# A change to a kernel

A Trainium2 kernel in Tile for eight cores. Each change is traced through the code before it is run; then its result is given, and at the end why.

## The inputs

From the reference program:

~~~python
kernel_name = 'mk_adj_preln_d1_adj_r2_c908dc'
_drawn_inputs = setup_float32
def setup_float32(seed: int=0):
    np.random.seed(seed)
    _w = jnp.asarray
    def _rec_inputs():
        import jax
        import jax.numpy as jnp
        _gk = jax.random.key(0)
        x = -8.776e-05 + 1 * jax.random.normal(jax.random.fold_in(_gk, 1), (10000, 128), jnp.float32)
        _a = jax.random.bernoulli(jax.random.fold_in(_gk, 2), 0.0002, (10000, 10000))
        _a = jnp.logical_or(_a, jnp.eye(10000, dtype=bool))
        _af = _a.astype(jnp.float32)
        _af = _af * jax.random.uniform(jax.random.fold_in(_gk, 3), (10000, 10000), jnp.float32, 0.05, 1)
        adj = _af
        return (x, adj)
    x, adj = _rec_inputs()
    def _L0_gnn_setup():
        import jax, jax.numpy as jnp
        import numpy as np
        N_USER = 10000
        N_ITEM = 10000
        HID = 128
        key = jax.random.key(0)
        k1, k2, k3, k4, k5, k6, k7 = jax.random.split(key, 7)
        scale = 1.0 / np.sqrt(HID)
        return {'user_feat': jax.random.normal(k1, (N_USER, HID), dtype=jnp.float32), 'item_feat': jax.random.normal(k2, (N_ITEM, HID), dtype=jnp.float32), 'adj': jax.random.uniform(k3, (N_USER, N_ITEM), dtype=jnp.float32), 'W_item': jax.random.uniform(k4, (HID, HID), dtype=jnp.float32, minval=-scale, maxval=scale), 'b_item': jax.random.uniform(k5, (HID,), dtype=jnp.float32, minval=-scale, maxval=scale), 'W_user': jax.random.uniform(k6, (HID, HID), dtype=jnp.float32, minval=-scale, maxval=scale), 'b_user': jax.random.uniform(k7, (HID,), dtype=jnp.float32, minval=-scale, maxval=scale)}
    _L0_gnn_all = _L0_gnn_setup()
    _L0_gnn_in = {k: v for k, v in _L0_gnn_all.items() if k in ('item_feat', 'W_item', 'b_item', 'W_user', 'b_user')}
    del _L0_gnn_all
    return {'x': x, 'adj': adj, 'L0_gnn_item_feat': _L0_gnn_in['item_feat'], 'L0_gnn_W_item': _L0_gnn_in['W_item'], 'L0_gnn_b_item': _L0_gnn_in['b_item'], 'L0_gnn_W_user': _L0_gnn_in['W_user'], 'L0_gnn_b_user': _L0_gnn_in['b_user']}
def setup_float32(seed=0):
    import zlib
    import numpy as np
    out = dict(_drawn_inputs(seed))
    spreads = {}
    factors = {}
    for name, (base, spread) in spreads.items():
        noise = np.random.default_rng([zlib.crc32(name.encode()), seed]).standard_normal(out[name].shape)
        drawn = base * np.exp(spread * noise) if base else spread * noise
        out[name] = jnp.asarray(drawn.astype(out[name].dtype))
    for name, factor in factors.items():
        out[name] = (out[name] * factor).astype(out[name].dtype)
    return out
def setup_inputs():
    return {k: jnp.asarray(v).astype(jnp.bfloat16) for k, v in setup_float32(0).items()}
~~~

## The kernel

This version passes the check below.

~~~python
from concourse import bass, mybir, masks
from concourse.libnrt import CoreAddress, get_dma_mask_from_physical
from concourse.replica_groups import logical_to_physical_core_id
BF = mybir.dt.bfloat16
F32 = mybir.dt.float32
U32 = mybir.dt.uint32
AF = mybir.ActivationFunctionType
OP = mybir.AluOpType
E = mybir.EngineType
GROUP = [list(range(8))]
P = 128
R0 = 1152
R = 1264
NT = 10
NNAT = 6
LAST_SPLIT = [(20, 30), (30, 36), (36, 40)]
def input_shard_spec():
    return {"L0_gnn_item_feat": (("core_b", "hbm"), None)}
def peer(arm, rank):
    phys = logical_to_physical_core_id(arm.logical - arm.logical % 8 + rank, arm.node_id_4)
    to = CoreAddress.from_physical(phys)
    same = phys == arm.pa.phys
    return to, (0xFFFF if same else get_dma_mask_from_physical(arm.pa.phys, phys))
def kernel(tc, ins, outs):
    nc = tc.nc
    adj, x, out = ins["adj"], ins["x"], outs[0]
    feat = ins["L0_gnn_item_feat"]
    pid = nc.sync.partition_id()
    with (
        tc.sbuf_pool(name="const", bufs=1) as cp,
        tc.sbuf_pool(name="tr", bufs=6) as trp,
        tc.psum_pool(name="ps", bufs=2) as psp,
        tc.psum_pool(name="pso", bufs=4) as pso,
        tc.manual_schedule(engines={E.SP, E.DVE, E.Activation, E.PE}),
    ):
        fl = cp.tile([P, 10, 2 * P], BF, name="fl")
        wi = cp.tile([P, P], BF, name="wi")
        wu = cp.tile([P, P], BF, name="wu")
        bias = cp.tile([P, P], BF, name="bias")
        bi = cp.tile([P, P], BF, name="bi")
        ident = cp.tile([P, P], BF, name="ident")
        ones = cp.tile([P, P], BF, name="ones")
        eps = cp.tile([P, 1], F32, name="eps")
        xs = cp.tile([P, NT, P], BF, name="xs")
        natl = [cp.tile([P, 4, 64 * (b - a)], BF, name=f"natl{a}") for a, b in LAST_SPLIT]
        nat = [cp.tile([P, 4, 1280], BF, name=f"nat{i}") for i in range(NNAT)]
        nc.scalar.dma_start(out=wi[:], in_=ins["L0_gnn_W_item"][:, :])
        nc.sync.dma_start(out=fl[:, 0:5, :], in_=feat[0:1280, :].rearrange("(q p e) f -> p q (e f)", p=P, e=2))
        nc.sync.dma_start(out=fl[:, 5:9, :], in_=feat[1280:2304, :].rearrange("(q p e) f -> p q (e f)", p=P, e=2))
        masks.make_identity(nc, ident[:])
        nc.vector.memset(eps[:], 1e-5)
        warm = cp.tile([P, 1], F32, name="warm")
        nc.scalar.activation(warm[:], eps[:], AF.Sqrt)
        nc.vector.memset(fl[96:128, 9, :], 0.0)
        nc.vector.memset(bias[:], 0.0)
        nc.vector.memset(ones[:], 0.0)
        nc.vector.memset(ones[0:1, :], 1.0)
        nc.vector.memset(xs[:, 8:10, :], 0.0)
        nc.sync.dma_start(out=fl[0:98, 9, :], in_=feat[2304:2500, :].rearrange("(p e) f -> p (e f)", e=2))
        nc.scalar.dma_start(out=bi[:], in_=ins["L0_gnn_b_item"][:].rearrange("(o f) -> o f", o=1).broadcast_to([P, P]))
        nc.gpsimd.dma_start(out=bias[0:1, :], in_=ins["L0_gnn_b_user"][:].rearrange("(o f) -> o f", o=1))
        nc.gpsimd.dma_start(out=wu[:], in_=ins["L0_gnn_W_user"][:, :])
        pid_a = nc.scalar.partition_id()
        def first_row(eng, p):
            return nc.s_assert_within(eng.snap(R * p - (R - R0) * ((p + 7) // 8)), 0, 10000 - R,
                                      skip_runtime_bounds_check_because="partition_id is in range(8)")
        first, first_a = first_row(nc.sync, pid), first_row(nc.scalar, pid_a)
        def x_load():
            nc.sync.dma_start(out=xs[:, 0:8, :].rearrange("p (s e) f -> p s (e f)", e=2),
                              in_=x[bass.ds(first, 1024), :].rearrange("(s p e) f -> p s (e f)", p=P, e=2))
            nc.sync.dma_start(out=xs[0:120, 8:10, :].rearrange("p e f -> p (e f)"),
                              in_=x[bass.ds(first + 1024, 240), :].rearrange("(p e) f -> p (e f)", e=2))
        for n in natl:
            nc.gpsimd.memset(n[:, 2:4, :], 0.0)
        nc.gpsimd.memset(natl[-1][:, :, 2500 - 64 * LAST_SPLIT[-1][0]:], 0.0)
        for i in range(1, NNAT, 2):
            nc.gpsimd.memset(nat[i][:, :, 1220:1280], 0.0)
        wT = cp.tile([P, 2, P], BF, name="wT")
        pw = psp.tile([P, 4, P], BF, name="ptr")
        nc.tensor.transpose(pw[:, 0, :], wi[:], ident[:])
        nc.scalar.copy(wT[:, 0, :], pw[:, 0, :])
        hl = cp.tile([P, 20, P], BF, name="hl")
        fT = cp.tile([P, 20, P], BF, name="fT")
        flv = fl[:].rearrange("p q (e f) -> p (q e) f", e=2)
        hcopies = []
        pts = {}
        def f_transposes(g):
            pts[g] = psp.tile([P, 4, P], BF, name="ptr")
            for k in range(4):
                nc.tensor.transpose(pts[g][:, k, :], flv[:, 4 * g + k, :], ident[:])
            nc.scalar.copy(fT[:, 4 * g:4 * g + 4, :], pts[g][:])
        f_transposes(0)
        for g in range(5):
            if g < 4:
                f_transposes(g + 1)
            ph = psp.tile([P, 4, P], F32, name="ph")
            for k in range(4):
                u = 4 * g + k
                nc.tensor.matmul(ph[:, k, :], lhsT=fT[:, u, :], rhs=wT[:, 0, :], start=True, stop=True)
            hcopies.append(nc.vector.tensor_tensor(hl[:, 4 * g:4 * g + 4, :], ph[:],
                                                   bi[:].rearrange("p (o f) -> p o f", o=1).broadcast_to([P, 4, P]),
                                                   OP.add))
        hs = [cp.tile([P, 4, 10 * P], BF, name=f"hs{i}") for i in range(2)]
        every = cp.tile([P, 7, 5, 2 * P], BF, name="every")
        osb = cp.tile([P, NT, P], BF, name="osb")
        uT = cp.tile([P, NT, P], BF, name="uT")
        un = cp.tile([P, NT, P], BF, name="un")
        st = cp.tile([P, NT, 6], F32, name="st")
        mv = cp.tile([P, NT, 2], F32, name="mv")
        rstd = cp.tile([P, NT], F32, name="rstd")
        nmr = cp.tile([P, NT], F32, name="nmr")
        def user_branch():
            for t in range(NT):
                nc.vector.bn_stats(st[:, t, :], xs[:, t, :])
            for t in range(NT):
                nc.vector.bn_aggr(mv[:, t, :], st[:, t, :])
            nc.scalar.activation(rstd[:], mv[:, :, 1], AF.Sqrt, bias=eps[:], scale=1.0)
            nc.vector.reciprocal(rstd[:], rstd[:])
            nc.vector.scalar_tensor_tensor(nmr[:], mv[:, :, 0], -1.0, rstd[:], OP.mult, OP.mult)
            for t in range(NT):
                nc.scalar.activation(un[:, t, :], xs[:, t, :], AF.Identity, bias=nmr[:, t:t + 1],
                                     scale=rstd[:, t:t + 1])
        def user_transposes():
            pw = psp.tile([P, 4, P], BF, name="ptr")
            nc.tensor.transpose(pw[:, 0, :], wu[:], ident[:])
            nc.scalar.copy(wT[:, 1, :], pw[:, 0, :])
            for t0 in range(0, NT, 4):
                n = min(4, NT - t0)
                pt = psp.tile([P, 4, P], BF, name="ptr")
                for k in range(n):
                    nc.tensor.transpose(pt[:, k, :], un[:, t0 + k, :], ident[:])
                nc.scalar.activation(uT[:, t0:t0 + n, :], pt[:, 0:n, :], AF.Relu)
        def hblk(q, e):
            o = (2 * (q % 20 // 4) + e) * P
            return hs[q // 20][:, q % 4, o:o + P]
        pos = {}
        gates = {(0, 1, 0): [2], (0, 1, 3): [4]}
        def load(t, hf):
            s, eo = t // 2, t % 2
            n = nat[(2 * t + hf) % NNAT]
            tr = trp.tile([P, 20, 4, 64], BF, name="tr")
            parts = [(20 * hf, 20 * hf + 20, n)]
            if t == NT - 1 and hf == 1:
                parts = [(qa, qb, natl[i]) for i, (qa, qb) in enumerate(LAST_SPLIT)]
            for qa, qb, n in parts:
                w = min(64 * qb, 2500) - 64 * qa
                rows = adj[bass.ds(first + 256 * s, 256 if s < 4 else 240), :]
                rows = rows.rearrange("(m e) (a j) -> e m a j", e=2, a=4)[eo][:, :, 64 * qa:64 * qa + w]
                for bl in range(4 if s < 4 else 3):
                    d = nc.sync.dma_start(out=n[:, bl, 0:w],
                                          in_=rows[32 * bl:32 * bl + 32].rearrange("r a j -> a r j"),
                                          **({"cond": pid > 0} if s == 4 and bl == 2 else {}))
                    for h in gates.get((t, hf, bl), []):
                        tc.add_manual_dep(d.ins, hcopies[h].ins.name,
                                          mybir.DependencyInfo(mybir.DependencyClass.Sync,
                                                               mybir.DependencyReason.DATA))
                if s == 4:
                    rows = adj[bass.ds(first_a + 1024, 240), :].rearrange("(m e) (a j) -> e a m j", e=2, a=4)[eo]
                    for a in range(4):
                        nc.scalar.dma_start(out=n[32 * a:32 * a + 24, 3, 0:w],
                                            in_=rows[a, 96:120, 64 * qa:64 * qa + w], cond=pid_a > 0)
                ql = qa - 20 * hf
                nq = qb - qa
                nc.vector.transpose(
                    tr[:, ql:ql + nq].bitcast(U32).rearrange("p q b r -> p b q r"),
                    n[:, :, 0:64 * nq].bitcast(U32).rearrange("p b (q r) -> p b q r", r=32))
            return tr
        def mms(t, hf, tr):
            if hf == 0:
                pos[t] = pso.tile([P, P], F32, name="po")
            po = pos[t]
            for ql in range(20):
                q = hf * 20 + ql
                trv = tr[:, ql, :, :].rearrange("p b (r e) -> p (b r) e", e=2)
                for e in range(2):
                    nc.tensor.matmul(po[:], lhsT=trv[:, :, e], rhs=hblk(q, e), start=(q == 0 and e == 0), stop=False)
        def umm(t):
            nc.tensor.matmul(pos[t][:], lhsT=uT[:, t, :], rhs=wT[:, 1, :], start=False, stop=False)
            nc.tensor.matmul(pos[t][:], lhsT=ones[:], rhs=bias[:], start=False, stop=True)
        with tc.collective(replica_groups=GROUP, shared_outs=[hs[0][:], hs[1][:], every[:]], sems=7) as cc:
            for hf in range(2):
                for arm in tc.SwitchCoreId([E.Pool], n=128):
                    me = arm.logical % 8
                    k = me % 4
                    xf = []
                    for i in range(4):
                        dsts = []
                        for r in range(me - k, me - k + 4):
                            to, m = peer(arm, r)
                            assert m == 0xFFFF
                            dsts.append(bass.Dst(hs[hf][32 * k:32 * k + 32, i, :], rid=to.rid, pnc=to.pnc,
                                                 write_sem=cc.sems[hf].sem))
                        src = hl[32 * i:32 * i + 32, 10 * hf:10 * hf + 10, :].rearrange("p u f -> p (u f)")
                        xf.append(bass.RemoteDMATransfer(dma_engine_mask=0xF << (4 * i), srcs=[src], dsts=dsts))
                    cc.remote_dma_fused(xf)
            for hf in range(2):
                cc.wait_inc(cc.sems[hf], 64, acquire=[hs[hf][:]])
            def epi(t):
                nc.vector.scalar_tensor_tensor(osb[:, t, :], pos.pop(t)[:], 0.0, xs[:, t, :], OP.max, OP.add)
                s = t // 2
                last = s == 4
                if t % 2 == 0 and not last:
                    return
                t0 = t if last else t - 1
                sem = cc.sems[2 + s]
                r0 = 256 * s
                dst = out[R0:, :].rearrange("(k i) f -> i k f", k=7)[r0:min(r0 + 256, R)]
                own = out[r0:min(r0 + 256, R0), :].rearrange("(p e) f -> p (e f)", e=2)
                for arm in tc.SwitchCoreId([E.Pool], n=128):
                    me = arm.logical % 8
                    if me > 0:
                        to, m = peer(arm, 0)
                        cc.remote_dma(every[:, me - 1, s, P * (t0 % 2):P * (t % 2 + 1)],
                                      osb[:, t0:t + 1, :].rearrange("p e f -> p (e f)"),
                                      remote_sem=sem, pid=to.pnc, routing_id=to.rid, dma_engine_mask=m)
                    elif t % 2 == 1:
                        total = sum(bin(peer(arm, r)[1]).count("1") for r in range(1, 8))
                        if not last:
                            nc.gpsimd.dma_start(out=own, in_=osb[:, t0:t + 1, :].rearrange("p e f -> p (e f)"))
                        cc.wait_inc(sem, total * (2 if last else 1), acquire=[every[:, :, s, :]])
                        if not last:
                            nc.gpsimd.dma_start(out=dst.rearrange("(p e) k f -> p k (e f)", e=2),
                                                in_=every[:, :, s, :])
                if last and t % 2 == 1:
                    for arm in tc.SwitchCoreId([E.SP], n=128):
                        if arm.logical % 8 == 0:
                            nc.sync.dma_start(out=own, in_=osb[0:64, 8:10, :].rearrange("p e f -> p (e f)"))
                            dv = dst.rearrange("(p e) k f -> p k (e f)", e=2)
                            nc.sync.dma_start(out=dv, in_=every[0:120, :, s, :])
            due = {}
            for t in range(NT - 1):
                due.setdefault(2 * t + 2 + max(0, 3 - t), []).append(t)
            trs = [load(0, 0)]
            x_load()
            trs.append(load(0, 1))
            user_branch()
            mms(0, 0, trs[0])
            mms(0, 1, trs[1])
            user_transposes()
            umm(0)
            for i in range(2, 2 * NT):
                tr = load(i // 2, i % 2)
                mms(i // 2, i % 2, tr)
                if i % 2:
                    umm(i // 2)
                for t in due.get(i, []):
                    epi(t)
            epi(NT - 1)
~~~

## The check

Each version is built for the chip and then run in the instruction-level simulator with its race detector on. The run must end, and the outputs must be finite and agree with the reference within bounds. A version can fail by a data race, a semaphore race, a deadlock, NaN or inf, wrong values, a read of memory that it has not written, or a refusal by the build. The simulator fills memory that was never written with NaN and refuses most reads of bytes that still belong to an earlier tile. Tile gives a tile its slot at its first write; tiles of one tag take their slots in the order in which the code first writes them, while other ready work may be reordered; a deadlock over slots is found when the kernel is built.

## Change 1, to the kernel above

~~~diff
--- before.py
+++ after.py
@@ -13,7 +13,7 @@
 R = 1264
 NT = 10
 NNAT = 6
-LAST_SPLIT = [(20, 30), (30, 36), (36, 40)]
+LAST_SPLIT = [(20, 32), (32, 40)]
 def input_shard_spec():
     return {"L0_gnn_item_feat": (("core_b", "hbm"), None)}
 def peer(arm, rank):
@@ -42,7 +42,7 @@
         ones = cp.tile([P, P], BF, name="ones")
         eps = cp.tile([P, 1], F32, name="eps")
         xs = cp.tile([P, NT, P], BF, name="xs")
-        natl = [cp.tile([P, 4, 64 * (b - a)], BF, name=f"natl{a}") for a, b in LAST_SPLIT]
+        natl = [cp.tile([P, 3, 64 * (b - a)], BF, name=f"natl{a}") for a, b in LAST_SPLIT]
         nat = [cp.tile([P, 4, 1280], BF, name=f"nat{i}") for i in range(NNAT)]
         nc.scalar.dma_start(out=wi[:], in_=ins["L0_gnn_W_item"][:, :])
         nc.sync.dma_start(out=fl[:, 0:5, :], in_=feat[0:1280, :].rearrange("(q p e) f -> p q (e f)", p=P, e=2))
@@ -60,18 +60,17 @@
         nc.scalar.dma_start(out=bi[:], in_=ins["L0_gnn_b_item"][:].rearrange("(o f) -> o f", o=1).broadcast_to([P, P]))
         nc.gpsimd.dma_start(out=bias[0:1, :], in_=ins["L0_gnn_b_user"][:].rearrange("(o f) -> o f", o=1))
         nc.gpsimd.dma_start(out=wu[:], in_=ins["L0_gnn_W_user"][:, :])
-        pid_a = nc.scalar.partition_id()
-        def first_row(eng, p):
-            return nc.s_assert_within(eng.snap(R * p - (R - R0) * ((p + 7) // 8)), 0, 10000 - R,
-                                      skip_runtime_bounds_check_because="partition_id is in range(8)")
-        first, first_a = first_row(nc.sync, pid), first_row(nc.scalar, pid_a)
+        first = nc.s_assert_within(nc.sync.snap(R * pid - (R - R0) * ((pid + 7) // 8)), 0, 10000 - R,
+                                   skip_runtime_bounds_check_because="partition_id is in range(8)")
         def x_load():
             nc.sync.dma_start(out=xs[:, 0:8, :].rearrange("p (s e) f -> p s (e f)", e=2),
                               in_=x[bass.ds(first, 1024), :].rearrange("(s p e) f -> p s (e f)", p=P, e=2))
             nc.sync.dma_start(out=xs[0:120, 8:10, :].rearrange("p e f -> p (e f)"),
                               in_=x[bass.ds(first + 1024, 240), :].rearrange("(p e) f -> p (e f)", e=2))
+        nat3 = cp.tile([P, 2, 2560], BF, name="nat3")
+        nc.gpsimd.memset(nat3[:].bitcast(U32), 0)
         for n in natl:
-            nc.gpsimd.memset(n[:, 2:4, :], 0.0)
+            nc.gpsimd.memset(n[:, 2, :].bitcast(U32), 0)
         nc.gpsimd.memset(natl[-1][:, :, 2500 - 64 * LAST_SPLIT[-1][0]:], 0.0)
         for i in range(1, NNAT, 2):
             nc.gpsimd.memset(nat[i][:, :, 1220:1280], 0.0)
@@ -134,6 +133,9 @@
             o = (2 * (q % 20 // 4) + e) * P
             return hs[q // 20][:, q % 4, o:o + P]
         pos = {}
+        def dep(later, earlier):
+            tc.add_manual_dep(later.ins, earlier.ins.name,
+                              mybir.DependencyInfo(mybir.DependencyClass.Sync, mybir.DependencyReason.DATA))
         gates = {(0, 1, 0): [2], (0, 1, 3): [4]}
         def load(t, hf):
             s, eo = t // 2, t % 2
@@ -151,20 +153,22 @@
                                           in_=rows[32 * bl:32 * bl + 32].rearrange("r a j -> a r j"),
                                           **({"cond": pid > 0} if s == 4 and bl == 2 else {}))
                     for h in gates.get((t, hf, bl), []):
-                        tc.add_manual_dep(d.ins, hcopies[h].ins.name,
-                                          mybir.DependencyInfo(mybir.DependencyClass.Sync,
-                                                               mybir.DependencyReason.DATA))
-                if s == 4:
-                    rows = adj[bass.ds(first_a + 1024, 240), :].rearrange("(m e) (a j) -> e a m j", e=2, a=4)[eo]
-                    for a in range(4):
-                        nc.scalar.dma_start(out=n[32 * a:32 * a + 24, 3, 0:w],
-                                            in_=rows[a, 96:120, 64 * qa:64 * qa + w], cond=pid_a > 0)
+                        dep(d, hcopies[h])
                 ql = qa - 20 * hf
                 nq = qb - qa
+                nbl = 4 if s < 4 else 3
                 nc.vector.transpose(
-                    tr[:, ql:ql + nq].bitcast(U32).rearrange("p q b r -> p b q r"),
-                    n[:, :, 0:64 * nq].bitcast(U32).rearrange("p b (q r) -> p b q r", r=32))
+                    tr[:, ql:ql + nq, 0:nbl].bitcast(U32).rearrange("p q b r -> p b q r"),
+                    n[:, 0:nbl, 0:64 * nq].bitcast(U32).rearrange("p b (q r) -> p b q r", r=32))
+                if s == 4:
+                    nc.vector.transpose(
+                        tr[:, ql:ql + nq, 3].bitcast(U32),
+                        nat3[:, eo, 64 * qa:64 * qb].bitcast(U32).rearrange("p (q r) -> p q r", r=32))
             return tr
+        def ragged_load():
+            rows = adj[bass.ds(first + 1216, 48), :].rearrange("(m e) (a j) -> a m e j", e=2, a=4)
+            for a in range(4):
+                nc.sync.dma_start(out=nat3[32 * a:32 * a + 24, :, 0:2500], in_=rows[a], cond=pid > 0)
         def mms(t, hf, tr):
             if hf == 0:
                 pos[t] = pso.tile([P, P], F32, name="po")
@@ -239,6 +243,8 @@
             user_transposes()
             umm(0)
             for i in range(2, 2 * NT):
+                if i == 13:
+                    ragged_load()
                 tr = load(i // 2, i % 2)
                 mms(i // 2, i % 2, tr)
                 if i % 2:
~~~

### Trace

1. The hunks in order.
 - `LAST_SPLIT` goes from three pieces to `[(20, 32), (32, 40)]`; the `natl` widths become 768 and 512.
 - `natl` tiles go from 4 blocks to 3.
 - `first_a` and `pid_a` are removed; only `first` on SP stays.
 - A new const tile `nat3` [P, 2, 2560] BF is zeroed on GpSimd as U32.
 - The `natl` memset covers block 2 only, as U32; the tail memset keeps its text.
 - `dep` helper replaces the inline manual dependency.
 - The Activation-queue loads of block 3 at s == 4 are removed; the vector transpose splits into blocks 0:3 and a block 3 read from `nat3`.
 - `ragged_load` adds four SP DMAs, called at i == 13.

2. Space. Old `natl`: 4·64·(10+6+4)·2 = 10240 bytes per partition. New: 3·64·20·2 = 7680. `nat3` adds 2·2560·2 = 10240. Net growth is 7680 bytes.
 Const sum of the new version: fl 5120; wi, wu, bias, bi, ident, ones 6·256 = 1536; eps, warm small; xs 2560; natl 7680; nat 6·10240 = 61440; nat3 10240; wT 512; hl 5120; fT 5120; hs 2·10240 = 20480; every 7·5·256·2 = 17920; osb, uT, un 7680; st 240, mv 80, rstd and nmr 80. That is about 145.8 KB. `tr` is 6·20·4·64·2 = 61440. Total is about 207.3 KB.
 In bytes: 5120+1536+2560+7680+61440+10240+512+5120+5120+20480+17920+7680+400 = 145808, plus eps and warm, padded to 32 each, 64, and some padding of st, mv, rstd, nmr (256+96+64+64 = 480 against 400): 145952. With 61440: 207392. The limit of about 208 KiB is about 212,800. The margin is about 5,400 bytes. It fits.

3. `memset` on `nat3[:].bitcast(U32)`: 2·2560 bf16 become 2·1280 words, whole and aligned. `n[:, 2, :].bitcast(U32)`: 768 or 512 elements become 384 or 256 words, at offset 2·768·2 bytes, a multiple of 4. Zero in U32 is zero in BF. GpSimd writing SBUF is legal.

4. Tail memset: `natl[-1][:, :, 2500 - 64 * 32:]` = columns 452:512 of all three blocks, since LAST_SPLIT[-1][0] = 32. For piece (32, 40), w = min(2560, 2500) − 2048 = 452. The DMA writes 0:452, the memset 452:512; 60 columns are zero. For piece (20, 32), w = 2048 − 1280 = 768, filled whole. All bytes the transpose reads are written for blocks 0 and 1.

5. Block 2 on core 0: the load is under `cond: pid > 0`. Is the block written otherwise? For t == 9, hf == 1, the `natl` memset of block 2 covers it. For t == 8 hf 0 and 1 and t == 9 hf 0, `nat[(2t+hf) % 6]` = 16%6 = 4, 17%6 = 5, 18%6 = 0 hold earlier adjacency in block 2: finite stale data from loads 10, 11, 12, giving only user rows past 1152 that core 0 does not store. Row count for core 0 in s == 4 is 128, 64 per parity: blocks 0 and 1. The rows of block 2 and 3 are discarded: `own` takes osb[0:64].

6. Does block 3 of `nat3` carry the same rows as before? Old: `rows[a, 96:120]` for parity eo, from first + 1024, m = 96..119, so row first + 1024 + 2·m + eo = first + 1216 + 2·(m−96) + eo. New: rows first + 1216, 48 rows, (m e) with m = 0..23. Same rows. The destination is `nat3[32a:32a+24, :, 0:2500]`, axis e of 2; `rows[a]` has shape m e j = 24, 2, 2500. Shapes match, and j is contiguous. Bound: first max 10000 − 1264 = 8736, +1216+48 = 10000. In range. The a split is 10000/4 = 2500, the same as before.

7. Transposed columns: `nat3[:, eo, 64·qa:64·qb]`. For hf 0: qa 0, qb 20, columns 0:1280. For the pieces: 1280:2048 and 2048:2560. Columns 2500:2560 stay zero from the memset, and partitions 24..31 of each quadrant stay zero. Does a column offset of 64·qa agree with the old source? Old loaded `rows[..., 64*qa : 64*qa + w]` into 0:w. Same mapping.

8. The transpose views. First: `tr[:, ql:ql + nq, 0:nbl]` is p q b r in U32, r = 32, rearranged to p b q r; input `n[:, 0:nbl, 0:64*nq]` as p b q r. For nbl 3 shapes are 128, 3, nq, 32 on both sides. Second: `tr[:, ql:ql+nq, 3].bitcast(U32)` is p q 32 with a q step of 128 words, input p q 32. Does DVE transpose swap 32×32 per 32-partition quadrant and per run of 32? The earlier form already walks r of 32 innermost with a strided outer dimension; the 3-D version has one dimension fewer. The bitcast acts on an innermost contiguous 64 bf16, so it is whole. ql for piece (32, 40) is 12, 12 + 8 = 20. In range.

9. For `natl` with 3 blocks: is n[:, 3] touched? `for bl in range(4 if s < 4 else 3)` gives bl 0..2 at s == 4, nbl = 3. No access outside.

10. Ordering of `nat3`. Memset on GpSimd early, DMAs at i == 13 (four, partitions 0:24, 32:56, 64:88, 96:120), reads at i = 16..19 by DVE. Tile tracks these as ordinary dependencies; the conditional DMA still counts as a writer, as the passing block 2 load under the same form of `cond` must satisfy its waits. Core 0 reads the memset zeros. Reading across loads: eo 0 and 1 both lie in a single transfer, and nothing writes `nat3` later.

11. What went with the removed block? The Activation queue's loads into `n` and their waits on the earlier transpose of that slot. Block 3 of `nat` at s == 4 is no longer written and no longer read, since nbl = 3. `tr` block 3 comes fully from `nat3`, so `mms` reads all of `tr[:, ql]` as written. `gates` name t = 0 only, and `d` is defined inside the bl loop.

12. Is the SP queue a place for a cycle? At i == 13 the SP loads wait for the GpSimd memset, which precedes the collective's Pool waits in code. The memset comes before the remote sends in Pool order, so it needs no peer. Loads behind it wait on DVE transposes of earlier slots. No loop arises. The descriptor count is 24·2 short runs of 5000 bytes, far under 65,535.

13. Pool time: the extra memset delays Pool work but not its order. `acquire` and semaphore counts in `cc` are unaltered, `sems=7` likewise. The SwitchCoreId arms on SP remain after all loads. `pid_a` and `first_a` have no remaining use: `cond=pid_a > 0` left with its block, and `x_load` uses `first`.

14. Weighing. No fault is found. The riskiest new access is the DVE read of `nat3[:, eo, ...]` where core 0 skips the load and where columns 2500:2560 and partitions 24:32 are never loaded; `nc.gpsimd.memset(nat3[:].bitcast(U32), 0)` closes it. What remains is a thin space margin of about 5.5 KB. The forecast is a pass.

Verdict before the run: it passes the check (chance of passing: 85 in 100).

### Result

The version deadlocked.

~~~text
concourse.bass_interp.DeadlockException: Deadlock detected!
Tile nat3_124 (needed by I-152, InstMemset from kernel.py::76) is waiting for a slot of tag 'nat3' (without tag= or offset=, a tile's tag is its name) of pool 'const' (bufs=1); all of that tag's slots are held by nat3_146.
If the tiles on a line above must be live at the same time, raise bufs= for their tag or give some of them another tag.
Core 0, ins I-691, InstDMACopy from kernel.py::152 deadlocked waiting for instruction I-690, InstDMACopy from kernel.py::152 to start in instruction I-691
Core 0, ins I-692, InstDMACopy from kernel.py::152 deadlocked waiting for instruction I-691, InstDMACopy from kernel.py::152 to start in instruction I-692
Core 0, ins I-694, InstStreamTranspose from kernel.py::160 deadlocked waiting for instruction I-692, InstDMACopy from kernel.py::152 to complete in instruction I-694
Core 0, ins I-694, InstStreamTranspose from kernel.py::160 deadlocked waiting for instruction I-691, InstDMACopy from kernel.py::152 to complete in instruction I-694
Core 0, ins I-694, InstStreamTranspose from kernel.py::160 deadlocked waiting for instruction I-152, InstMemset from kernel.py::76 to complete in instruction I-694
Core 0, ins I-695, InstMatmult from kernel.py::180 deadlocked waiting for instruction I-694, InstStreamTranspose from kernel.py::160 to complete in instruction I-695
Core 0, ins I-696, InstMatmult from kernel.py::180 deadlocked waiting for instruction I-694
~~~

## Trying a fix

The message says `nat3_124`, needed by the memset I-152 at line 76, waits for the one slot of tag 'nat3' in pool 'const', held by `nat3_146`. A tile's tag defaults to its name. Line 76 is `nc.gpsimd.memset(nat[i][:, :, 1220:1280], 0.0)`, and at i = 3 that tile was already named by `f"nat{i}"`. The change's `nat3 = cp.tile([P, 2, 2560], BF, name="nat3")` takes the same tag, and its memset comes first, so it holds the slot until its reads at i = 16 to 19. Load 3 needs `nat[3]` before that: the transpose I-694 waits on I-152, a cycle. The repair must supply a slot for each live tile. A distinct name does so; bufs=2 would double every tag in the pool. The names `natl20`, `natl32`, `hs0` and `hs1` collide with nothing.

~~~diff
--- before.py
+++ after.py
@@ -68,5 +68,5 @@
             nc.sync.dma_start(out=xs[0:120, 8:10, :].rearrange("p e f -> p (e f)"),
                               in_=x[bass.ds(first + 1024, 240), :].rearrange("(p e) f -> p (e f)", e=2))
-        nat3 = cp.tile([P, 2, 2560], BF, name="nat3")
+        nat3 = cp.tile([P, 2, 2560], BF, name="ragged")
         nc.gpsimd.memset(nat3[:].bitcast(U32), 0)
         for n in natl:
~~~

With its own tag the new tile no longer holds the slot of `nat[3]`, so memset I-152 can run. The price is the second slot of 10240 bytes, which step 2 already counted: 207392 of about 212992 bytes. The conditional loads of `nat3` and the split transposes have not been run yet and may hide a second fault, but rows, shapes and zeroed bytes agree. A pass is likely. Chance of passing: 88 in 100.

The patched version passed the check.

The run confirms that a separate tag cures the deadlock. It adds no order and keeps all of the change. No run tested another hunk alone, and the patched version was not run on a chip. The try's "bufs=2 would double every tag in the pool" holds for the pool's argument; the message also offers "raise bufs= for their tag". No other name needs mending.

## Why change 1 failed

A tile's tag defaults to its name, and with `bufs=1` a tag's one slot goes to the first tile written and is free after that tile's last use. Tiles of one tag are first written in code order, so the late reads, which fill `tr` tiles, cannot run ahead of the `tr` tile of load 3. Before the change no other tile bore the name that `f"nat{i}"` gives at i = 3.

On a chip. The build stops while the instructions are being ordered, so no program exists and nothing reaches a chip.

The trace in hindsight. Step 12 went wrong: "No loop arises". It listed the waits on the GpSimd memset and on earlier transposes but never asked whether a tile could fail to get its slot. Step 2 had both names in one sum, "nat 6·10240 = 61440" and "nat3 10240", and assumed two allocations.

The sum is therefore wrong for the failing version. The two tiles are 4·1280·2 and 2·2560·2 bytes, both 10240, in one slot, so the trace's total of 207392 drops to 197152 and net growth is −2560, not 7680. Its figures fit the patched version, which has a separate tag.

Step 10 followed the new tile's writers and readers without the older tile of that name, and step 14's "No fault is found" rested on these. Step 13's "the extra memset delays Pool work" is too mild: the memset of `nat[3]` never gets to run. The deadlock does not turn on step 12's "the collective's Pool waits"; `cc.wait_inc` as called here only declares a coming count and holds no engine. The names, the order of the two memsets and the late reads were all printed.

To carry over. When a change adds a tile to a pool, compare its tag, by default its name, with every other tag in that pool, with f-string names expanded. If one matches, compare the first write and last use of each tile of that tag, and see whether more of them than `bufs` must be live at once.
